# A change to a kernel

A Trainium2 kernel in raw Bass for eight cores. Each change is traced through the code before it is run; then its result is given, and at the end why.

## The inputs

From the reference program:

~~~python
kernel_name = 'mk_recurrent_d1_jaxref_2048_3717c6'
~~~

The reference program's inputs, by name, type and shape, before any split over the cores:

~~~text
L0_attn_x: float32 [4, 4096, 2048]
L0_attn_nu_log: float32 [256]
L0_attn_theta_log: float32 [256]
L0_attn_B_re: float32 [256, 2048]
L0_attn_B_im: float32 [256, 2048]
L0_attn_C_re: float32 [2048, 256]
L0_attn_C_im: float32 [2048, 256]
L0_attn_D: float32 [2048]
L0_ffn_w_router: float32 [2048]
L0_ffn_b_router: float32 []
L0_ffn_norm1_w: float32 [2048]
L0_ffn_wv: float32 [2048, 2048]
L0_ffn_bv: float32 [2048]
L0_ffn_wo: float32 [2048, 2048]
L0_ffn_norm2_w: float32 [2048]
L0_ffn_w_gate: float32 [2048, 5632]
L0_ffn_w_up: float32 [2048, 5632]
L0_ffn_w_down: float32 [5632, 2048]
~~~

## The kernel

This version passes the check below. Parts that the changes do not touch are left out, as marked.

~~~python
import numpy as np
import contextlib
import concourse.bass as bass
import concourse.mybir as mybir
from concourse.bass_utils import run_bass_kernel_spmd
F32 = mybir.dt.float32
BF16 = mybir.dt.bfloat16
U8 = mybir.dt.uint8
AL = mybir.AluOpType
AF = mybir.ActivationFunctionType
D = 2048
NK = 16
T = 2048
TS = 1024
NSUB = 2
FFC = 44
NG = 2
NR = 5
NWT = 32 + 2 * FFC + 3 * NK
L = 512
NCH = T // L
INV_D = float(np.float32(1.0 / D))
TWOPI = float(np.float32(2 * np.pi))
PI = float(np.pi)
C_NU, C_TH, C_MAG, C_COS, C_SIN = 0, 2, 4, 6, 8
C_S1, C_S2 = 10, 12
C_SW = 14
C_GR, C_GIM = 16, 18
C_BS = 20
C_T1, C_GAM = 24, 26
C_WR, C_WI = 28, 30
STARTS = [2, 5, 8, 11, 14, 16, 18, 20]
def stream_tile(w):
    if w < 64:
        return w % 32
    return 32 + (w - 64) % (NWT - 32)
def w_p3(s, e):
    return 32 * s + e
def w_p4(s, d):
    return 32 * s + NK + d
def w_p5(s, j):
    return 64 + (NWT - 32) * s + 2 * j
def w_p6(s, d):
    return 64 + (NWT - 32) * s + 2 * FFC + 3 * d
def unit_bank(u):
    return u % 4 if u < 32 else (u - 32) % 6
def gu_pair(s, n):
    return n % 3 if s == 0 else (n + 2) % 4
def dn_bank(d):
    return 4 if d % 2 == 0 else 0
def hsq_no(s, d):
    return 32 + NK * s + d
def u_units(c):
    return 3 * c if c < NCH else 3 * NCH + 2 * (c - NCH)
def build_nc():
    nc = bass.Bass("TRN2", target_bir_lowering=False)
    xT = nc.dram_tensor("xT", [D, T], F32, kind="ExternalInput")
    xNB = nc.dram_tensor("xNB", [D, T], F32, kind="ExternalInput")
    wst = nc.dram_tensor("wst", [NWT, 128, 2048], F32, kind="ExternalInput")
    Bcat = nc.dram_tensor("Bcat", [128, NK * 512], F32, kind="ExternalInput")
    vparams = nc.dram_tensor("vparams", [128, 64], F32, kind="ExternalInput")
    router_w = nc.dram_tensor("router_w", [128, 16], F32, kind="ExternalInput")
    lru_in = nc.dram_tensor("lru_in", [128, 4], F32, kind="ExternalInput")
    brouter = nc.dram_tensor("brouter", [128, 1], F32, kind="ExternalInput")
    cmask = nc.dram_tensor("cmask", [128, 1], F32, kind="ExternalInput")
    out_d = nc.dram_tensor("out", [D, T], F32, kind="ExternalOutput")
    hsp = nc.dram_tensor("hspill", [D, T], F32)
    rowsp = nc.dram_tensor("rowspill", [2 * NSUB, TS], F32)
    masksp = nc.dram_tensor("maskspill", [NSUB, TS], U8)
    m_bc = nc.alloc_sbuf_tensor("m_bc", [128, T], F32)
    r_bc = nc.alloc_sbuf_tensor("r_bc", [128, T], F32)
    rr1_bc = nc.alloc_sbuf_tensor("rr1_bc", [128, T], F32)
    mask_bc = nc.alloc_sbuf_tensor("mask_bc", [128, T], U8)
    Hbf = nc.alloc_sbuf_tensor("Hbf", [128, 4 * T], BF16)
    vp = nc.alloc_sbuf_tensor("vp", [128, 64], F32)
    small = nc.alloc_sbuf_tensor("small", [128, 32], F32)
    ones_f = nc.alloc_sbuf_tensor("ones_f", [128, 128], F32)
    ones_bf = nc.alloc_sbuf_tensor("ones_bf", [128, 128], BF16)
    negones_bf = nc.alloc_sbuf_tensor("negones_bf", [128, 1], BF16)
    cmask_sb = nc.alloc_sbuf_tensor("cmask_sb", [128, 1], F32)
    br_sb = nc.alloc_sbuf_tensor("br_sb", [128, 1], F32)
    sw_sb = nc.alloc_sbuf_tensor("sw_sb", [128, 16], F32)
    tm = nc.alloc_sbuf_tensor("tm", [128, 80], F32)
    tm_mask = nc.alloc_sbuf_tensor("tm_mask", [128, 8], U8)
    arena = nc.alloc_sbuf_tensor("arena", [128, 164 * 256], F32)
    arena_bf = arena.ap().bitcast(BF16)
    def arF(off_kb, cols):
        return arena[:, off_kb * 256:off_kb * 256 + cols]
    def arB(off_kb, cols):
        return arena_bf[:, off_kb * 512:off_kb * 512 + cols]
    ps = [nc.alloc_psum_tensor("ps%d" % i, [128, 512], F32) for i in range(8)]
    x0 = [arF(4 * k, TS) for k in range(NK)]
    v_pl = [arB(2 * e, TS) for e in range(NK)]
    h2_pl = [arB(32 + 2 * k, TS) for k in range(NK)]
    h1_pl = [arB(64 + 2 * k, TS) for k in range(NK)]
    ff_pl = [arB(2 * j if j < 16 else 96 + 2 * (j - 16) if j < 28 else 64 + 2 * (j - 28), TS)
             for j in range(FFC)]
    xl = [arF(96, TS), arF(100, TS)]
    hr0 = [arF(104, TS), arF(108, TS)]
    accS, accR = arF(104, TS), arF(108, TS)
    rowQ, rowR = arF(112, TS), arF(116, TS)
    xh = [arF(120 + 4 * i, TS) for i in range(4)]
    hsq = [arB(136, TS), arB(138, TS)]
    gx = [arF(136, 512), arF(138, 512)]
    t5 = [arF(140, 512), arF(142, 512)]
    ring = [arB(144 + 4 * i, 2048) for i in range(NR)]
    rms2 = [rr1_bc[:, s * TS:(s + 1) * TS] for s in range(NSUB)]
    hr1 = rr1_bc[:, 0:TS]
    tab = arF(112, 4 * L)
    Rre = [tab[:, 2 * g * L:(2 * g + 1) * L] for g in range(NG)]
    Rim = [tab[:, (2 * g + 1) * L:(2 * g + 2) * L] for g in range(NG)]
    tA, tB = arF(96, 256), arF(97, 256)
    bcat = arB(64, NK * 512)
    up_all = arF(80, 4 * L)
    upl = [up_all[:, i * L:(i + 1) * L] for i in range(4)]
    cpl = [arF(88 + 2 * i, L) for i in range(4)]
    pT = [rr1_bc[:, 0:L], rr1_bc[:, L:2 * L]]
    xc = [arB(120, NK * L), arB(96, NK * L)]
    sqr = [arB(24 + i, L) for i in range(8)]
    nbm, nbr = arF(136, L), arF(138, L)
    xc_buf = [0, 1, 0, 1, 0, 0, 0, 0]
    xc_use = [1, 1, 2, 2, 3, 4, 5, 6]
    es = contextlib.ExitStack()
    def sem(name):
        return es.enter_context(nc.semaphore(name))
    small_in = sem("small_in")
    x0_in = [sem("x0_in%d" % i) for i in range(NK)]
    xl_in = [sem("xl_in0"), sem("xl_in1")]
    xh_in = [sem("xh_in%d" % i) for i in range(4)]
    hr_in = [sem("hr_in0"), sem("hr_in1"), sem("hr_in2")]
    x6_in = [sem("x6_in0"), sem("x6_in1")]
    h6_in = [sem("h6_in0"), sem("h6_in1")]
    w_in = [sem("w_in%d" % i) for i in range(NR)]
    b_in = sem("b_in")
    xc_in = [sem("xc_in0"), sem("xc_in1")]
    tm_in = sem("tm_in")
    row_out = sem("row_out")
    bc_in = sem("bc_in")
    spilled = [sem("spilled%d" % i) for i in range(4)]
    spilled_x0 = sem("spilled_x0")
    stored = [sem("stored0"), sem("stored1")]
    ones_set = sem("ones_set")
    act_set = sem("act_set")
    dve_set = sem("dve_set")
    s2_mm = sem("s2_mm")
    s2_ev = sem("s2_ev")
    acc_rdy = sem("acc_rdy")
# ... lines 148 to 155 left out
    xl_sub = sem("xl_sub")
    h1_rdy = sem("h1_rdy")
    p_mm = sem("p_mm")
    p_ev = sem("p_ev")
    v_rdy = sem("v_rdy")
    hsq_rdy = sem("hsq_rdy")
    hsq_mm = sem("hsq_mm")
    rms_dve = sem("rms_dve")
# ... lines 164 to 180 left out
    ps_free = sem("ps_free")
    sel_rdy = sem("sel_rdy")
    g_rdy = sem("g_rdy")
    ep_done = sem("ep_done")
    def smc(c, w=1):
        return small[:, c:c + w]
    def tensor(E):
        def weights(w):
            E.wait_ge(w_in[w % NR], 16 * (w // NR + 1))
            return ring[w % NR]
        def square_sum(n, bank, first, last):
            E.wait_ge(hsq_rdy, n + 1)
            for q in range(2):
                mm = E.matmul(ps[bank + q][:, :], ones_bf[:, :], hsq[n % 2][:, q * 512:(q + 1) * 512],
                              start=first, stop=last)
            mm.then_inc(hsq_mm, 1)
        def x_sum(s):
            E.wait_ge(acc_rdy, s + 1)
            for q in range(2):
                E.matmul(ps[6 + q][:, :], ones_f[:, :], accS[:, q * 512:(q + 1) * 512],
                         start=True, stop=True).then_inc(sm_mm, 1)
        def u_pair(c, pr):
            buf = xc[xc_buf[c]]
            E.wait_ge(xc_in[xc_buf[c]], 64 * xc_use[c])
            E.wait_ge(u_ev, u_units(c) + (1 if c < NCH else 0) + pr)
            for i in range(2):
                for k in range(NK):
                    p = k * 512 + (pr + 2 * i) * 128
                    mm = E.matmul(ps[6 + i][:, :], bcat[:, p:p + 128], buf[:, k * L:(k + 1) * L],
                                  start=k == 0, stop=k == NK - 1)
            mm.then_inc(u_mm, 1)
        def nb_sums(c):
            buf = xc[xc_buf[c]]
            E.wait_ge(xc_in[xc_buf[c]], 64 * xc_use[c])
            E.wait_ge(u_ev, u_units(c))
            for k in range(NK):
                E.matmul(ps[6][:, :], ones_bf[:, :], buf[:, k * L:(k + 1) * L], start=k == 0, stop=k == NK - 1)
            for k in range(NK):
                E.wait_ge(nsq_rdy, NK * c + k + 1)
                mm = E.matmul(ps[7][:, :], ones_bf[:, :], sqr[k % 8], start=k == 0, stop=k == NK - 1)
                if k < NK - 1:
                    mm.then_inc(nsq_mm, 1)
            mm.then_inc(u_mm, 1)
        def b_sums():
            E.wait_ge(b_in, 16)
            for pl in range(4):
                for k in range(NK):
                    p = k * 512 + pl * 128
                    mm = E.matmul(ps[6][:, pl:pl + 1], bcat[:, p:p + 128], negones_bf[:, :],
                                  start=k == 0, stop=k == NK - 1)
            mm.then_inc(bs_mm, 1)
# ... lines 232 to 236 left out
        for k in range(NK):
            E.wait_ge(x0_in[k], 16)
            for q in range(2):
                mm = E.matmul(ps[2 + q][0:1, :], sw_sb[:, k:k + 1], x0[k][:, q * 512:(q + 1) * 512],
                              start=k == 0, stop=k == NK - 1)
            if k == NK - 1:
# ... lines 243 to 246 left out
        for s in range(NSUB):
            for e in range(NK):
                wt = weights(w_p3(s, e))
                for q in range(2):
# ... lines 251 to 253 left out
                    if u >= 4:
                        E.wait_ge(p_ev, u - 3 if s == 0 else u - 5)
                    for k in range(NK):
                        if e == 0 and q == 0:
                            E.wait_ge(h1_rdy, NK * s + k + 1)
                        mm = E.matmul(ps[unit_bank(u)][:, :], wt[:, k * 128:(k + 1) * 128],
                                      h1_pl[k][:, q * 512:(q + 1) * 512], start=k == 0, stop=k == NK - 1)
# ... lines 261 to 265 left out
                if s == 1 and e < 2:
                    square_sum(hsq_no(0, NK - 2 + e), 6, False, e == 1)
            for d in range(NK):
                wt = weights(w_p4(s, d))
                for q in range(2):
                    u = 64 * s + 32 + 2 * d + q
                    if s == 0 and d == 0:
                        E.wait_ge(p_ev, u - 3)
                    elif s == 0 and d == 2:
                        E.wait_ge(row_cp, 3)
                    else:
                        E.wait_ge(p_ev, u - 5)
                    for e in range(NK):
                        if d == 0:
# ... lines 280 to 292 left out
                if d >= 2:
                    if d == 2 and s == 0:
                        E.wait_ge(row_cp, 4)
                    elif d == 2:
                        E.wait_ge(rms_dve, 1)
                    square_sum(hsq_no(s, d - 2), 6, d == 2, False)
        for s in range(NSUB):
            for j in range(FFC):
                wg = weights(w_p5(s, j))
                if j == 0:
                    E.wait_ge(h2_rdy, NK * (s + 1))
                for q in range(2):
                    n = 2 * j + q
                    bank = 2 * gu_pair(s, n)
                    if s == 0 and n < 3:
                        E.wait_ge(p_ev, 124 + 2 * n)
                    elif s == 0:
                        E.wait_ge(ff_rdy, n - 2)
                    elif n < 2:
                        E.wait_ge(ps_free, 29 + n)
                    elif n < 4:
                        E.wait_ge(ps_free, 29 + n)
                    else:
                        E.wait_ge(ff_rdy, 2 * FFC + n - 3)
                    for k in range(NK):
                        mm = E.matmul(ps[bank][:, :], wg[:, k * 128:(k + 1) * 128],
                                      h2_pl[k][:, q * 512:(q + 1) * 512], start=k == 0, stop=k == NK - 1)
                    mm.then_inc(g_mm, 1)
                if s == 0 and j == 0:
                    square_sum(hsq_no(1, NK - 2), 6, False, False)
                    square_sum(hsq_no(1, NK - 1), 6, False, True)
                if s == 0 and j == 1:
                    E.wait_ge(rms_dve, 2)
                    b_sums()
                if s == 0 and j in STARTS[:NCH]:
                    if j == STARTS[0]:
                        E.wait_ge(bs_ev, 1)
                    nb_sums(STARTS.index(j))
                if s == 0 and j - 1 in STARTS:
                    u_pair(STARTS.index(j - 1), 1)
                wu = weights(w_p5(s, j) + 1)
                for q in range(2):
                    bank = 2 * gu_pair(s, 2 * j + q) + 1
# ... lines 336 to 338 left out
                    mm.then_inc(up_mm, 1)
                if s == 0 and j in STARTS:
                    u_pair(STARTS.index(j), 0)
            for d in range(NK):
                b0 = dn_bank(d)
                for q in range(2):
                    if d >= 2:
                        E.wait_ge(ps_free, 32 * s + 2 * (d - 2) + q + 1)
                    elif d == 0:
                        E.wait_ge(ff_rdy, 2 * FFC * s + 2 * FFC - 1 if s == 0 else 4 * FFC - 2)
                    else:
# ... lines 350 to 369 left out
    def vector(E):
# ... lines 371 to 394 left out
        def mean_of(s):
            for q in range(2):
                cc = s * TS + q * 512
                E.wait_ge(sm_mm, 2 * s + q + 1)
                mm = E.tensor_single_scalar(m_bc[:, cc:cc + 512], ps[6 + q][:, :], INV_D, AL.mult)
            mm.then_inc(m_rdy, 1)
            E.drain()
        M, Q, R = tm[:, 0:8], tm[:, 8:16], tm[:, 16:24]
# ... lines 403 to 423 left out
        def token_mask(s):
            E.wait_ge(tm_root, s + 1)
            E.tensor_tensor(t1, t1, rc, AL.mult)
            E.drain()
            E.tensor_scalar(tm_mask[:, :], t1, br_sb[:, 0:1], 0.0, AL.add, AL.is_gt).then_inc(tm_msk, 1)
        def h1_sub(s, k):
            if s == 0:
                E.tensor_tensor(x0[k], x0[k], m_bc[:, 0:TS], AL.subtract).then_inc(xl_sub, 1)
            else:
                E.wait_ge(xl_in[k % 2], 16 * (NK // 2 + k // 2 + 1))
                E.tensor_tensor(xl[k % 2], xl[k % 2], m_bc[:, TS:2 * TS], AL.subtract).then_inc(xl_sub, 1)
        def rms_of(s):
            E.wait_ge(hsq_mm, hsq_no(s, NK))
            for q in range(2):
                E.tensor_scalar(rms2[s][:, q * 512:(q + 1) * 512], ps[6 + q][:, :], INV_D, 1e-6, AL.mult, AL.add)
            E.drain()
            E.reciprocal(rms2[s][:, 0:512], rms2[s][:, 0:512])
            E.reciprocal(rms2[s][:, 512:1024], rms2[s][:, 512:1024])
            E.drain().then_inc(rms_dve, 1)
        def h2_scale(s, i):
            if s == 1:
                E.wait_ge(hr_in[2], 16 * (i + 1))
                E.tensor_tensor(hr1, hr1, rms2[1], AL.mult).then_inc(h2_tt, 1)
                return
            buf = hr0[i % 2]
            src = x0[NK - 1 - i] if i < 8 else buf
            if i >= 8:
                E.wait_ge(hr_in[i % 2], 16 * ((i - 8) // 2 + 1))
            elif i >= 2:
                E.wait_ge(h2_rdy, i - 1)
            E.tensor_tensor(buf, src, rms2[0], AL.mult).then_inc(h2_tt, 1)
        def table_level(t):
            g, n = t % 2, 2 << (t // 2)
            re, im = Rre[g], Rim[g]
            pre, pim, t1 = smc(C_S1 + g), smc(C_S2 + g), smc(C_T1 + g)
            if t < 2:
                E.memset(re[:, 0:1], 1.0)
                E.memset(im[:, 0:1], 0.0)
                E.tensor_copy(re[:, 1:2], smc(C_COS + g))
                E.tensor_single_scalar(im[:, 1:2], smc(C_SIN + g), -1.0, AL.mult)
                E.drain()
            a, b, c, d = re[:, n - 1:n], im[:, n - 1:n], re[:, 1:2], im[:, 1:2]
            E.tensor_tensor(pre, a, c, AL.mult)
            E.tensor_tensor(t1, b, d, AL.mult)
            E.tensor_tensor(pim, a, d, AL.mult)
            E.drain()
            E.tensor_tensor(pre, pre, t1, AL.subtract)
            E.drain()
            E.tensor_tensor(t1, b, c, AL.mult)
            E.drain()
            E.tensor_tensor(pim, pim, t1, AL.add)
            E.drain()
            sA, sB = tA[:, 0:n], tB[:, 0:n]
            E.tensor_single_scalar(sA, re[:, 0:n], pre, AL.mult)
            E.tensor_single_scalar(sB, im[:, 0:n], pim, AL.mult)
            E.drain()
            E.tensor_tensor(re[:, n:2 * n], sA, sB, AL.subtract)
            E.drain()
            E.tensor_single_scalar(sA, re[:, 0:n], pim, AL.mult)
            E.tensor_single_scalar(sB, im[:, 0:n], pre, AL.mult)
            E.drain()
            E.tensor_tensor(im[:, n:2 * n], sA, sB, AL.add)
            E.drain()
        re_end, im_end = slice(L - 1, 4 * L, 2 * L), slice(2 * L - 1, 4 * L, 2 * L)
        re_one, im_one = slice(1, 4 * L, 2 * L), slice(L + 1, 4 * L, 2 * L)
        def chunk_turn():
            a, b, c, d = tab[:, re_end], tab[:, im_end], tab[:, re_one], tab[:, im_one]
            E.tensor_tensor(smc(C_WR, 2), a, c, AL.mult)
            E.tensor_tensor(smc(C_S1, 2), b, d, AL.mult)
            E.tensor_tensor(smc(C_WI, 2), a, d, AL.mult)
            E.tensor_tensor(smc(C_S2, 2), b, c, AL.mult)
            E.drain()
            E.tensor_tensor(smc(C_WR, 2), smc(C_WR, 2), smc(C_S1, 2), AL.subtract)
            E.tensor_tensor(smc(C_WI, 2), smc(C_WI, 2), smc(C_S2, 2), AL.add)
            E.drain()
            E.tensor_single_scalar(smc(C_WI, 2), smc(C_WI, 2), -1.0, AL.mult)
            E.drain()
        def nb_var_of(c):
            E.wait_ge(u_mm, u_units(c) + 1)
            E.tensor_single_scalar(nbm, ps[6][:, :], INV_D, AL.mult)
            E.drain()
            E.tensor_tensor(pT[0], nbm, nbm, AL.mult)
            E.drain()
            E.scalar_tensor_tensor(nbr, ps[7][:, :], INV_D, pT[0], AL.mult, AL.subtract).then_inc(u_ev, 1)
            E.drain()
            E.tensor_single_scalar(nbr, nbr, 1e-5, AL.add)
            E.drain()
            E.reciprocal(nbr, nbr)
            E.drain().then_inc(nb_var, 1)
# ... lines 513 to 525 left out
        def turn(g):
            ur, ui, cr, ci = upl[2 * g], upl[2 * g + 1], cpl[2 * g], cpl[2 * g + 1]
            E.tensor_tensor(pT[0], ur, Rre[g], AL.mult)
            E.tensor_tensor(cr, ui, Rim[g], AL.mult)
            E.tensor_tensor(pT[1], ur, Rim[g], AL.mult)
            E.tensor_tensor(ci, ui, Rre[g], AL.mult)
            E.drain()
            E.tensor_tensor(cr, pT[0], cr, AL.subtract)
            E.tensor_tensor(ci, pT[1], ci, AL.add)
            E.drain()
# ... lines 536 to 555 left out
        def turn_back(c, g):
            gr, gi = upl[2 * g], upl[2 * g + 1]
            cc = (c % NCH) * L
            hr = Hbf[:, 2 * g * T + cc:2 * g * T + cc + L]
            hi = Hbf[:, (2 * g + 1) * T + cc:(2 * g + 1) * T + cc + L]
            E.scalar_tensor_tensor(cpl[0], gr, smc(C_GAM + g), Rre[g], AL.mult, AL.mult)
            E.scalar_tensor_tensor(cpl[1], gi, smc(C_GAM + g), Rim[g], AL.mult, AL.mult)
            E.scalar_tensor_tensor(cpl[2], gi, smc(C_GAM + g), Rre[g], AL.mult, AL.mult)
            E.scalar_tensor_tensor(cpl[3], gr, smc(C_GAM + g), Rim[g], AL.mult, AL.mult)
            E.drain()
            E.tensor_tensor(hr, cpl[0], cpl[1], AL.add)
            E.tensor_tensor(hi, cpl[3], cpl[2], AL.subtract)
            E.drain()
# ... lines 569 to 574 left out
        for k in range(NK):
            E.wait_ge(x0_in[k], 16)
            if k == 0:
                continue
            E.tensor_tensor(accS, x0[0] if k == 1 else accS, x0[k], AL.add)
            E.drain()
            if k % 2 == 1 and k < 9:
# ... lines 582 to 591 left out
        for s in range(NSUB):
            c0 = s * TS
            for e in range(NK):
                if s == 1 and e == 0:
                    E.wait_ge(bc_in, 96)
                for q in range(2):
                    n = 32 * s + 2 * e + q
                    u = 64 * s + 2 * e + q
                    cc = c0 + q * 512
                    E.wait_ge(p_mm, u + 1)
                    if n >= 2:
                        E.wait_ge(v_rdy, n - 1)
                    E.tensor_tensor(t5[q], ps[unit_bank(u)][:, :], rr1_bc[:, cc:cc + 512],
                                    AL.mult).then_inc(p_ev, 1)
                if s == 0:
                    E.wait_ge(xl_in[e % 2], 16 * (e // 2 + 1))
                    if e == 0:
                        E.tensor_copy(accS, xl[0])
                        E.tensor_single_scalar(accR, xl[0], sw_sb[:, 0:1], AL.mult).then_inc(st_acc, 1)
                    else:
                        E.tensor_tensor(accS, accS, xl[e % 2], AL.add)
                        E.scalar_tensor_tensor(accR, xl[e % 2], sw_sb[:, e:e + 1], accR,
                                               AL.mult, AL.add).then_inc(st_acc, 1)
                    E.drain()
                if s == 1 and e == 2:
                    rms_of(0)
                    E.wait_ge(rms_rdy, 1)
                if s == 1 and e >= 4:
                    table_level(e - 4)
                    h2_scale(0, e - 4)
            if s == 0:
                E.sem_inc(acc_rdy, 1)
            for d in range(NK):
                u = 64 * s + 32 + 2 * d
                if s == 0 and d == 1:
                    mean_of(1)
                if s == 0 and d >= 8:
                    xt = x0[d]
                else:
                    n = d if s == 0 else 8 + d
                    xt = xh[n % 4]
                    E.wait_ge(xh_in[n % 4], 16 * (n // 4 + 1))
                    E.tensor_tensor(xt, xt, m_bc[:, c0:c0 + TS], AL.subtract)
                    E.drain()
                E.tensor_tensor(xt, xt, r_bc[:, c0:c0 + TS], AL.mult)
                E.drain()
                for q in range(2):
                    E.wait_ge(p_mm, u + q + 1)
                    E.tensor_tensor(xt[:, q * 512:(q + 1) * 512], xt[:, q * 512:(q + 1) * 512],
                                    ps[unit_bank(u + q)][:, :], AL.add).then_inc(p_ev, 1)
                if s == 0 and d >= 1:
                    h1_sub(1, d - 1)
                    if d == NK - 1:
                        h1_sub(1, d)
                    if d == 6:
                        token_var(1)
                    if d == 8:
                        token_mask(1)
                if s == 1 and d < 4:
                    h2_scale(0, 12 + d)
                    table_level(12 + d)
                if s == 1 and d == 4:
                    chunk_turn()
        for s in range(NSUB):
            c0 = s * TS
            for j in range(FFC):
                if s == 0 and j in STARTS[:NCH]:
                    nb_var_of(STARTS.index(j))
                for q in range(2):
                    n = 2 * FFC * s + 2 * j + q
                    E.wait_ge(silu_rdy, n + 1)
                    E.wait_ge(up_mm, n + 1)
                    E.tensor_tensor(ff_pl[j][:, q * 512:(q + 1) * 512], t5[q],
                                    ps[2 * gu_pair(s, 2 * j + q) + 1][:, :], AL.mult).then_inc(ff_rdy, 1)
                    if s == 0 and q == 0 and j - 1 in STARTS:
                        turn(1)
                    if s == 0 and q == 0 and j - 2 in STARTS[NCH:]:
                        turn_back(STARTS.index(j - 2), 0)
                if s == 0 and j == 0:
                    rms_of(1)
                if s == 0 and j == 1:
                    E.wait_ge(bs_mm, 1)
                    for pl in range(4):
                        E.tensor_copy(smc(C_BS + [0, 2, 1, 3][pl]), ps[6][:, pl:pl + 1])
                    E.drain().then_inc(bs_ev, 1)
                if s == 0 and j - 1 in STARTS:
                    scan(STARTS.index(j - 1))
                if s == 0 and j - 2 in STARTS[NCH:]:
                    turn_back(STARTS.index(j - 2), 1)
                    if j - 2 == STARTS[-1]:
                        E.sem_inc(h_made, 1)
                if s == 0 and j in STARTS:
                    u_out(STARTS.index(j), 0)
                    turn(0)
                    u_out(STARTS.index(j), 1)
            for d in range(NK):
                b0 = dn_bank(d)
                n = NK * s + d
                x6, h6 = xh[d % 2], xh[2 + d % 2]
                if s == 0 and d >= 1 and d <= 8:
                    if d == 1:
# ... lines 693 to 696 left out
                for q in range(2):
                    cs = slice(q * 512, (q + 1) * 512)
                    cc = c0 + q * 512
                    E.tensor_tensor(gx[q], x6[:, cs], m_bc[:, cc:cc + 512], AL.subtract)
                E.drain()
                for q in range(2):
                    cc = c0 + q * 512
                    E.tensor_tensor(gx[q], gx[q], r_bc[:, cc:cc + 512], AL.mult)
                E.drain()
                for q in range(2):
                    cs = slice(q * 512, (q + 1) * 512)
                    cc = c0 + q * 512
                    E.wait_ge(dn_mm, 6 * (NK * s + d) + 3 * q + 3)
                    E.tensor_tensor(h6[:, cs], h6[:, cs], ps[b0 + q][:, :], AL.add)
                    E.scalar_tensor_tensor(t5[q], gx[q], vp[:, d:d + 1], ps[b0 + 2 + q][:, :],
                                           AL.mult, AL.add).then_inc(ps_free, 1)
                    E.drain()
                    E.copy_predicated(gx[q], mask_bc[:, cc:cc + 512], h6[:, cs]).then_inc(sel_rdy, 1)
                    E.wait_ge(g_rdy, 32 * s + 2 * d + q + 1)
                    E.tensor_tensor(t5[q], t5[q], gx[q], AL.mult)
# ... lines 717 to 720 left out
    def scalar(E):
        def decay_part(step):
            if step == 0:
# ... lines 724 to 729 left out
                E.drain().then_inc(act_set, 1)
            elif step == 1:
                E.wait_ge(dve_set, 1)
                E.activation(smc(C_MAG, 2), smc(C_MAG, 2), AF.Exp, bias=0.0, scale=1.0)
# ... lines 734 to 736 left out
                E.drain()
            elif step == 2:
                E.wait_ge(dve_set, 2)
                E.activation(smc(C_GAM, 2), smc(C_GAM, 2), AF.Sqrt, bias=0.0, scale=1.0).then_inc(act_set, 1)
                E.copy(smc(C_S1, 2), smc(C_TH, 2)).then_inc(act_set, 1)
            else:
# ... lines 743 to 745 left out
                E.drain().then_inc(act_set, 1)
        def square(n, src):
            if n >= 2:
                E.wait_ge(hsq_mm, n - 1)
            E.activation(hsq[n % 2], src, AF.Square, bias=0.0, scale=1.0).then_inc(hsq_rdy, 1)
        def rows_out(row, bank):
            E.copy(row[0:1, 0:512], ps[bank][0:1, :])
            E.copy(row[0:1, 512:1024], ps[bank + 1][0:1, :]).then_inc(row_cp, 1)
        def token_root(s):
            E.wait_ge(tm_var, s + 1)
            E.activation(tm[:, 56:72], tm[:, 56:72], AF.Sqrt, bias=0.0, scale=1.0).then_inc(tm_root, 1)
        def h1_scale(s, k):
            E.wait_ge(xl_sub, NK * s + k + 1)
            if s == 1:
                E.wait_ge(p_mm, 32)
            E.activation(h1_pl[k], x0[k] if s == 0 else xl[k % 2], AF.Identity, bias=0.0,
                         scale=vp[:, 16 + k:16 + k + 1]).then_inc(h1_rdy, 1)
        def hr_load(s, i):
            if s == 0:
                k = NK - 1 - i
                E.wait_ge(spilled[k % 4], 16 * (k // 4 + 1))
                E.wait_ge(h2_rdy, i - 1)
                E.dma_start(out=hr0[i % 2], in_=hsp[k * 128:(k + 1) * 128, 0:TS]).then_inc(hr_in[i % 2], 16)
            else:
                E.wait_ge(spilled[i % 4], 16 * ((8 + i) // 4 + 1))
                E.wait_ge(h2_rdy, NK + i)
                E.dma_start(out=hr1, in_=hsp[i * 128:(i + 1) * 128, TS:2 * TS]).then_inc(hr_in[2], 16)
        def h2_cast(s, i):
            n = NK * s + i
            k = NK - 1 - i if s == 0 else i
            if s == 0 and i == 0:
                E.wait_ge(spilled_x0, 128)
            E.wait_ge(h2_tt, n + 1)
            E.activation(h2_pl[k], hr0[i % 2] if s == 0 else hr1, AF.Identity, bias=0.0,
                         scale=vp[:, 32 + k:32 + k + 1]).then_inc(h2_rdy, 1)
        def nb_square(c, k):
            n = NK * c + k
            buf = xc[xc_buf[c]]
            if k == 0:
                E.wait_ge(xc_in[xc_buf[c]], 64 * xc_use[c])
            if k >= 8:
                E.wait_ge(nsq_mm, (NK - 1) * c + k - 7)
            elif c >= 1:
                E.wait_ge(u_mm, u_units(c - 1) + 1)
            E.activation(sqr[k % 8], buf[:, k * L:(k + 1) * L], AF.Square, bias=0.0, scale=1.0).then_inc(nsq_rdy, 1)
        E.dma_start(out=small[:, 0:4], in_=lru_in.ap()).then_inc(small_in, 16)
        E.dma_start(out=sw_sb[:, :], in_=router_w.ap()).then_inc(small_in, 16)
        E.dma_start(out=vp[:, :], in_=vparams.ap()).then_inc(small_in, 16)
        E.dma_start(out=br_sb[:, :], in_=brouter.ap()).then_inc(small_in, 16)
        E.dma_start(out=cmask_sb[:, :], in_=cmask.ap()).then_inc(small_in, 16)
        E.wait_ge(small_in, 80)
        for k in range(NK):
            if k % 2 == 0 and k < 8:
                decay_part(k // 2)
            E.wait_ge(x0_in[k], 16)
            square(k, x0[k])
        E.wait_ge(r_mm, 1)
        rows_out(rowR, 2)
# ... lines 804 to 809 left out
        for s in range(NSUB):
            for e in range(NK):
                for q in range(2):
                    u = 64 * s + 2 * e + q
                    E.wait_ge(p_ev, u + 1)
                    E.activation(v_pl[e][:, q * 512:(q + 1) * 512], t5[q], AF.Identity,
                                 bias=vp[:, 48 + e:48 + e + 1], scale=1.0).then_inc(v_rdy, 1)
                if s == 0:
                    E.wait_ge(xl_in[e % 2], 16 * (e // 2 + 1))
                    square(NK + e, xl[e % 2])
                if s == 1 and e == 2:
                    E.wait_ge(rms_dve, 1)
# ... lines 822 to 826 left out
            for d in range(NK):
                if s == 0 and d == 1:
                    E.wait_ge(hsq_mm, 2 * NK)
                    rows_out(rowQ, 4)
                if s == 0 and d == 2:
                    E.wait_ge(r_mm, 2)
                    rows_out(rowR, 6)
                E.wait_ge(p_ev, 64 * s + 32 + 2 * d + 2)
                square(hsq_no(s, d), x0[d] if s == 0 and d >= 8 else xh[d % 4])
                if s == 0 and d >= 1:
                    h1_scale(1, d - 1)
                    if d == NK - 1:
                        h1_scale(1, d)
                    if d == 7:
                        token_root(1)
# ... lines 842 to 845 left out
        for s in range(NSUB):
            for j in range(FFC):
                for q in range(2):
                    n = 2 * FFC * s + 2 * j + q
                    E.wait_ge(g_mm, n + 1)
                    if j >= 1:
                        E.wait_ge(ff_rdy, n - 1)
                    elif s == 1:
                        E.wait_ge(ep_done, 31 + q)
                    E.activation(t5[q], ps[2 * gu_pair(s, 2 * j + q)][:, :], AF.Silu, bias=0.0,
                                 scale=1.0).then_inc(silu_rdy, 1)
                if s == 0 and j == 0:
                    E.wait_ge(rms_dve, 2)
                    E.activation(rms2[1], rms2[1], AF.Sqrt, bias=0.0, scale=1.0).then_inc(rms_rdy, 1)
                if s == 0 and j in STARTS[:NCH]:
                    c = STARTS.index(j)
                    for k in range(8, NK):
                        nb_square(c, k)
                    E.wait_ge(nb_var, c + 1)
                    E.activation(nbr, nbr, AF.Sqrt, bias=0.0, scale=1.0).then_inc(nb_root, 1)
                if s == 0 and j + 1 in STARTS[:NCH]:
                    for k in range(8):
                        nb_square(STARTS.index(j + 1), k)
            if s == 0:
                hr_load(1, 0)
# ... lines 871 to 881 left out
    def sync(E):
        def rows_of(t, k, s):
            return t[k * 128:(k + 1) * 128, s * TS:(s + 1) * TS]
        def xl_load(n):
            if n >= NK + 2:
                E.wait_ge(h1_rdy, n - 1)
            elif n >= 2:
                E.wait_ge(st_acc, n - 1)
                E.wait_ge(hsq_rdy, NK + n - 1)
            E.dma_start(out=xl[n % 2], in_=rows_of(xT, n % NK, 1)).then_inc(xl_in[n % 2], 16)
        def xh_load(n):
            if n >= 4:
                E.wait_ge(spilled[n % 4], 16 * (n // 4))
                E.wait_ge(hsq_rdy, (hsq_no(0, n - 4) if n < 12 else hsq_no(1, n - 12)) + 1)
            E.dma_start(out=xh[n % 4], in_=rows_of(xT, n if n < 8 else n - 8, 0 if n < 8 else 1)
                        ).then_inc(xh_in[n % 4], 16)
        def to_tokens(s):
            E.wait_ge(m_rdy, s + 1)
            E.wait_ge(row_cp, 2 * s + 2)
            E.dma_start(out=tm[:, 0:8], in_=m_bc[0:1, s * TS:(s + 1) * TS]).then_inc(tm_in, 16)
            E.dma_start(out=tm[:, 8:16], in_=rowQ[0:1, :]).then_inc(tm_in, 16)
            E.dma_start(out=tm[:, 16:24], in_=rowR[0:1, :]).then_inc(tm_in, 16)
        def to_rows(s):
            E.wait_ge(tm_root, s + 1)
            for i in range(2):
                E.dma_start(out=rowsp[2 * s + i].rearrange("(p j) -> p j", j=8),
                            in_=tm[:, 56 + 8 * i:64 + 8 * i]).then_inc(row_out, 16)
            E.wait_ge(tm_msk, s + 1)
            E.dma_start(out=masksp[s].rearrange("(p j) -> p j", j=8), in_=tm_mask[:, :]).then_inc(row_out, 16)
            E.wait_ge(row_out, 48 * (s + 1))
            cs = slice(s * TS, (s + 1) * TS)
            E.dma_start(out=rr1_bc[:, cs], in_=rowsp[2 * s + 1:2 * s + 2, :].broadcast_to([128, TS])
                        ).then_inc(bc_in, 16)
            E.dma_start(out=r_bc[:, cs], in_=rowsp[2 * s:2 * s + 1, :].broadcast_to([128, TS])
                        ).then_inc(bc_in, 16)
            E.dma_start(out=mask_bc[:, cs], in_=masksp[s:s + 1, :].broadcast_to([128, TS])).then_inc(bc_in, 16)
        for k in range(NK):
            E.dma_start(out=x0[k], in_=rows_of(xT, k, 0)).then_inc(x0_in[k], 16)
        for n in range(2):
            xl_load(n)
        for n in range(3):
            xh_load(n)
        to_tokens(0)
        to_rows(0)
        for n in range(2, NK + 2):
            xl_load(n)
        for s in range(NSUB):
            for d in range(NK):
                if s == 0 and d < 8:
                    xh_load(d + 3)
                elif s == 1 and d + 11 < 24:
                    xh_load(d + 11)
                E.wait_ge(p_ev, 64 * s + 32 + 2 * d + 2)
                if s == 0 and d >= 8:
                    E.dma_start(out=rows_of(hsp, d, s), in_=x0[d]).then_inc(spilled_x0, 16)
                else:
                    E.dma_start(out=rows_of(hsp, d, s), in_=xh[d % 4]).then_inc(spilled[d % 4], 16)
                if s == 0 and d == 4:
                    to_tokens(1)
                if s == 0 and d == 9:
                    to_rows(1)
                if s == 0 and d >= 1 and d + 1 < NK:
                    xl_load(NK + d + 1)
        def x6_load(s, d):
            if NK * s + d >= 2:
                E.wait_ge(ep_done, 2 * (NK * s + d - 2) + 2)
            E.dma_start(out=xh[d % 2], in_=rows_of(xT, d, s)).then_inc(x6_in[d % 2], 16)
        def h6_load(s, d):
            n = NK * s + d
            if n >= 2:
                E.wait_ge(stored[d % 2], 16 * (n // 2))
            E.dma_start(out=xh[2 + d % 2], in_=rows_of(hsp, d, s)).then_inc(h6_in[d % 2], 16)
        E.wait_ge(u_mm, u_units(2 * NCH))
        for i in range(4):
            E.wait_ge(spilled[i], 16 * 6)
        E.wait_ge(spilled_x0, 16 * 8)
        for n in range(2):
            x6_load(0, n)
            h6_load(0, n)
        for n in range(2 * NK):
            s, d = n // NK, n % NK
            E.wait_ge(ep_done, 2 * n + 2)
            E.dma_start(out=rows_of(out_d, d, s), in_=xh[2 + d % 2]).then_inc(stored[d % 2], 16)
            if n + 2 < 2 * NK:
                x6_load((n + 2) // NK, (n + 2) % NK)
# ... lines 967 to 969 left out
    def gpsimd(E):
        def b_load():
            E.wait_ge(p_mm, 96)
            E.dma_start(out=bcat, in_=Bcat.ap()).then_inc(b_in, 16)
        def chunk_load(c):
            buf = xc[xc_buf[c]].rearrange("p (k t) -> p k t", k=NK)
            src = (xNB if c < NCH else xT).ap().rearrange("(k p) t -> p k t", p=128)
            if c == 0:
                for i in range(4):
                    E.wait_ge(spilled[i], 16 * 6)
                E.wait_ge(hsq_rdy, 64)
            elif c == 1:
                E.wait_ge(h2_rdy, NK)
            elif c < 5:
                E.wait_ge(u_mm, u_units(c - 1))
            else:
                E.wait_ge(u_mm, u_units(c))
            cc = (c % NCH) * L
            for i in range(4):
                E.dma_start(out=buf[:, 4 * i:4 * i + 4, :],
                            in_=src[:, 4 * i:4 * i + 4, cc:cc + L]).then_inc(xc_in[xc_buf[c]], 16)
        for w in range(64 + 2 * (NWT - 32)):
            if w >= NR:
                used = w - NR
                i = (used - 64) % (NWT - 32)
                s = (used - 64) // (NWT - 32)
                if used < 64:
                    E.wait_ge(p_mm, 2 * used + 2)
                elif i < 2 * FFC:
                    E.wait_ge(up_mm if i % 2 else g_mm, 2 * (FFC * s + i // 2) + 2)
                else:
                    d, t = (i - 2 * FFC) // 3, (i - 2 * FFC) % 3
                    E.wait_ge(dn_mm, 6 * (NK * s + d) + 3 + t + 1)
                if used == w_p4(1, 8):
                    b_load()
                if used == w_p4(1, 15):
                    chunk_load(1)
                    chunk_load(0)
                for c in range(2, 2 * NCH):
                    if used == w_p5(0, STARTS[c - 2 if c < 5 else c - 1] + 1) + 1:
                        chunk_load(c)
            E.dma_start(out=ring[w % NR], in_=wst[stream_tile(w)]).then_inc(w_in[w % NR], 16)
    with nc.Block() as block:
        block.tensor(tensor)
# ... lines 1014 to 1017 left out
    es.close()
    return nc
_CACHE = {}
def _pack_inputs(inputs):
# ... lines 1022 to 1044 left out
    def col16(v):
        return np.ascontiguousarray(np.asarray(v, f32).reshape(NK, 128).T)
    vparams = np.zeros((128, 64), f32)
    vparams[:, 0:16] = col16(inputs["L0_attn_D"])
# ... lines 1049 to 1065 left out
        m.update(xT=xs, xNB=xnb, cmask=cm)
        in_maps.append(m)
    return in_maps
def kernel(**inputs):
    in_maps = _pack_inputs(inputs)
    if "nc" not in _CACHE:
        _CACHE["nc"] = build_nc()
    nc = _CACHE["nc"]
    res = run_bass_kernel_spmd(nc, in_maps, core_ids=list(range(8)))
    out = np.empty((4, 4096, D), np.float32)
    for c in range(8):
        b, half = c // 2, c % 2
        out[b, half * T:(half + 1) * T, :] = res.results[c]["out"].T
    return out
~~~

## The check

Each version is built for the chip and then run in the instruction-level simulator with its race detector on. The run must end, and the outputs must be finite and agree with the reference within bounds. A version can fail by a data race, a semaphore race, a deadlock, NaN or inf, wrong values, a read of memory that it has not written, or a refusal by the build. The simulator fills memory that was never written with NaN and refuses most reads of bytes that still belong to an earlier tile.

## Change 1, to the kernel above

~~~diff
--- before.py
+++ after.py
@@ -29,7 +29,7 @@
 C_BS = 20
 C_T1, C_GAM = 24, 26
 C_WR, C_WI = 28, 30
-STARTS = [2, 5, 8, 11, 14, 16, 18, 20]
+STARTS = [3, 6, 9, 12, 14, 16, 19, 21]
 def stream_tile(w):
     if w < 64:
         return w % 32
@@ -48,6 +48,10 @@
     return n % 3 if s == 0 else (n + 2) % 4
 def dn_bank(d):
     return 4 if d % 2 == 0 else 0
+def xh_no(s, d):
+    if s == 0:
+        return d if d < 8 else None
+    return None if d in (4, 5) else 8 + d if d < 4 else 6 + d
 def hsq_no(s, d):
     return 32 + NK * s + d
 def u_units(c):
@@ -109,7 +113,7 @@
     tab = arF(112, 4 * L)
     Rre = [tab[:, 2 * g * L:(2 * g + 1) * L] for g in range(NG)]
     Rim = [tab[:, (2 * g + 1) * L:(2 * g + 2) * L] for g in range(NG)]
-    tA, tB = arF(96, 256), arF(97, 256)
+    tA, tB = arF(136, 256), arF(137, 256)
     bcat = arB(64, NK * 512)
     up_all = arF(80, 4 * L)
     upl = [up_all[:, i * L:(i + 1) * L] for i in range(4)]
@@ -132,12 +136,13 @@
     h6_in = [sem("h6_in0"), sem("h6_in1")]
     w_in = [sem("w_in%d" % i) for i in range(NR)]
     b_in = sem("b_in")
-    xc_in = [sem("xc_in0"), sem("xc_in1")]
+    xc_in = [[sem("xc_in%d%d" % (b, i)) for i in range(4)] for b in range(2)]
     tm_in = sem("tm_in")
     row_out = sem("row_out")
     bc_in = sem("bc_in")
     spilled = [sem("spilled%d" % i) for i in range(4)]
     spilled_x0 = sem("spilled_x0")
+    spilled_xl = [sem("spilled_xl0"), sem("spilled_xl1")]
     stored = [sem("stored0"), sem("stored1")]
     ones_set = sem("ones_set")
     act_set = sem("act_set")
@@ -184,6 +189,14 @@
     ep_done = sem("ep_done")
     def smc(c, w=1):
         return small[:, c:c + w]
+    def o_tile(s, d):
+        if xh_no(s, d) is None:
+            return x0[d] if s == 0 else xl[d % 2]
+        return xh[xh_no(s, d) % 4]
+    def spill_sem(s, d):
+        if xh_no(s, d) is None:
+            return (spilled_x0, 128) if s == 0 else (spilled_xl[d % 2], 16)
+        return spilled[xh_no(s, d) % 4], 16 * (xh_no(s, d) // 4 + 1)
     def tensor(E):
         def weights(w):
             E.wait_ge(w_in[w % NR], 16 * (w // NR + 1))
@@ -201,19 +214,21 @@
                          start=True, stop=True).then_inc(sm_mm, 1)
         def u_pair(c, pr):
             buf = xc[xc_buf[c]]
-            E.wait_ge(xc_in[xc_buf[c]], 64 * xc_use[c])
             E.wait_ge(u_ev, u_units(c) + (1 if c < NCH else 0) + pr)
             for i in range(2):
                 for k in range(NK):
+                    if i == 0 and k % 4 == 0:
+                        E.wait_ge(xc_in[xc_buf[c]][k // 4], 16 * xc_use[c])
                     p = k * 512 + (pr + 2 * i) * 128
                     mm = E.matmul(ps[6 + i][:, :], bcat[:, p:p + 128], buf[:, k * L:(k + 1) * L],
                                   start=k == 0, stop=k == NK - 1)
             mm.then_inc(u_mm, 1)
         def nb_sums(c):
             buf = xc[xc_buf[c]]
-            E.wait_ge(xc_in[xc_buf[c]], 64 * xc_use[c])
             E.wait_ge(u_ev, u_units(c))
             for k in range(NK):
+                if k % 4 == 0:
+                    E.wait_ge(xc_in[xc_buf[c]][k // 4], 16 * xc_use[c])
                 E.matmul(ps[6][:, :], ones_bf[:, :], buf[:, k * L:(k + 1) * L], start=k == 0, stop=k == NK - 1)
             for k in range(NK):
                 E.wait_ge(nsq_rdy, NK * c + k + 1)
@@ -321,7 +336,7 @@
                 if s == 0 and j == 0:
                     square_sum(hsq_no(1, NK - 2), 6, False, False)
                     square_sum(hsq_no(1, NK - 1), 6, False, True)
-                if s == 0 and j == 1:
+                if s == 0 and j == 2:
                     E.wait_ge(rms_dve, 2)
                     b_sums()
                 if s == 0 and j in STARTS[:NCH]:
@@ -617,20 +632,23 @@
                     rms_of(0)
                     E.wait_ge(rms_rdy, 1)
                 if s == 1 and e >= 4:
-                    table_level(e - 4)
                     h2_scale(0, e - 4)
+                if s == 1 and e >= 3:
+                    for t in range(2 * (e - 3), 2 * (e - 2)) if e < 6 else [e]:
+                        table_level(t)
             if s == 0:
                 E.sem_inc(acc_rdy, 1)
             for d in range(NK):
                 u = 64 * s + 32 + 2 * d
                 if s == 0 and d == 1:
                     mean_of(1)
-                if s == 0 and d >= 8:
-                    xt = x0[d]
-                else:
-                    n = d if s == 0 else 8 + d
-                    xt = xh[n % 4]
-                    E.wait_ge(xh_in[n % 4], 16 * (n // 4 + 1))
+                xt = o_tile(s, d)
+                n = xh_no(s, d)
+                if s == 1 or n is not None:
+                    if n is None:
+                        E.wait_ge(xl_in[d % 2], 16 * NK + 16)
+                    else:
+                        E.wait_ge(xh_in[n % 4], 16 * (n // 4 + 1))
                     E.tensor_tensor(xt, xt, m_bc[:, c0:c0 + TS], AL.subtract)
                     E.drain()
                 E.tensor_tensor(xt, xt, r_bc[:, c0:c0 + TS], AL.mult)
@@ -649,7 +667,6 @@
                         token_mask(1)
                 if s == 1 and d < 4:
                     h2_scale(0, 12 + d)
-                    table_level(12 + d)
                 if s == 1 and d == 4:
                     chunk_turn()
         for s in range(NSUB):
@@ -669,7 +686,7 @@
                         turn_back(STARTS.index(j - 2), 0)
                 if s == 0 and j == 0:
                     rms_of(1)
-                if s == 0 and j == 1:
+                if s == 0 and j == 2:
                     E.wait_ge(bs_mm, 1)
                     for pl in range(4):
                         E.tensor_copy(smc(C_BS + [0, 2, 1, 3][pl]), ps[6][:, pl:pl + 1])
@@ -763,11 +780,11 @@
         def hr_load(s, i):
             if s == 0:
                 k = NK - 1 - i
-                E.wait_ge(spilled[k % 4], 16 * (k // 4 + 1))
+                E.wait_ge(*spill_sem(0, k))
                 E.wait_ge(h2_rdy, i - 1)
                 E.dma_start(out=hr0[i % 2], in_=hsp[k * 128:(k + 1) * 128, 0:TS]).then_inc(hr_in[i % 2], 16)
             else:
-                E.wait_ge(spilled[i % 4], 16 * ((8 + i) // 4 + 1))
+                E.wait_ge(*spill_sem(1, i))
                 E.wait_ge(h2_rdy, NK + i)
                 E.dma_start(out=hr1, in_=hsp[i * 128:(i + 1) * 128, TS:2 * TS]).then_inc(hr_in[2], 16)
         def h2_cast(s, i):
@@ -781,8 +798,8 @@
         def nb_square(c, k):
             n = NK * c + k
             buf = xc[xc_buf[c]]
-            if k == 0:
-                E.wait_ge(xc_in[xc_buf[c]], 64 * xc_use[c])
+            if k % 4 == 0:
+                E.wait_ge(xc_in[xc_buf[c]][k // 4], 16 * xc_use[c])
             if k >= 8:
                 E.wait_ge(nsq_mm, (NK - 1) * c + k - 7)
             elif c >= 1:
@@ -832,7 +849,7 @@
                     E.wait_ge(r_mm, 2)
                     rows_out(rowR, 6)
                 E.wait_ge(p_ev, 64 * s + 32 + 2 * d + 2)
-                square(hsq_no(s, d), x0[d] if s == 0 and d >= 8 else xh[d % 4])
+                square(hsq_no(s, d), o_tile(s, d))
                 if s == 0 and d >= 1:
                     h1_scale(1, d - 1)
                     if d == NK - 1:
@@ -889,12 +906,17 @@
                 E.wait_ge(st_acc, n - 1)
                 E.wait_ge(hsq_rdy, NK + n - 1)
             E.dma_start(out=xl[n % 2], in_=rows_of(xT, n % NK, 1)).then_inc(xl_in[n % 2], 16)
-        def xh_load(n):
+        def xh_load(s, d):
+            n = xh_no(s, d)
+            if n is None:
+                E.wait_ge(h1_rdy, 2 * NK)
+                E.dma_start(out=xl[d % 2], in_=rows_of(xT, d, s)).then_inc(xl_in[d % 2], 16)
+                return
             if n >= 4:
+                prev = [(t, k) for t in range(2) for k in range(NK) if xh_no(t, k) == n - 4][0]
                 E.wait_ge(spilled[n % 4], 16 * (n // 4))
-                E.wait_ge(hsq_rdy, (hsq_no(0, n - 4) if n < 12 else hsq_no(1, n - 12)) + 1)
-            E.dma_start(out=xh[n % 4], in_=rows_of(xT, n if n < 8 else n - 8, 0 if n < 8 else 1)
-                        ).then_inc(xh_in[n % 4], 16)
+                E.wait_ge(hsq_rdy, hsq_no(*prev) + 1)
+            E.dma_start(out=xh[n % 4], in_=rows_of(xT, d, s)).then_inc(xh_in[n % 4], 16)
         def to_tokens(s):
             E.wait_ge(m_rdy, s + 1)
             E.wait_ge(row_cp, 2 * s + 2)
@@ -919,29 +941,37 @@
             E.dma_start(out=x0[k], in_=rows_of(xT, k, 0)).then_inc(x0_in[k], 16)
         for n in range(2):
             xl_load(n)
-        for n in range(3):
-            xh_load(n)
+        for d in range(3):
+            xh_load(0, d)
         to_tokens(0)
         to_rows(0)
         for n in range(2, NK + 2):
             xl_load(n)
         for s in range(NSUB):
             for d in range(NK):
-                if s == 0 and d < 8:
-                    xh_load(d + 3)
-                elif s == 1 and d + 11 < 24:
-                    xh_load(d + 11)
-                E.wait_ge(p_ev, 64 * s + 32 + 2 * d + 2)
-                if s == 0 and d >= 8:
-                    E.dma_start(out=rows_of(hsp, d, s), in_=x0[d]).then_inc(spilled_x0, 16)
-                else:
-                    E.dma_start(out=rows_of(hsp, d, s), in_=xh[d % 4]).then_inc(spilled[d % 4], 16)
+                if s == 0 and d < 5:
+                    xh_load(0, d + 3)
+                elif s == 0 and d < 8:
+                    xh_load(1, d - 5)
+                elif s == 1 and d < 5:
+                    xh_load(1, [3, 6, 7, 8, 9][d])
+                elif s == 1 and 7 <= d < NK - 3:
+                    xh_load(1, d + 3)
+                if s == 1 or d < 8:
+                    E.wait_ge(p_ev, 64 * s + 32 + 2 * d + 2)
+                    E.dma_start(out=rows_of(hsp, d, s), in_=o_tile(s, d)).then_inc(spill_sem(s, d)[0], 16)
                 if s == 0 and d == 4:
                     to_tokens(1)
                 if s == 0 and d == 9:
                     to_rows(1)
                 if s == 0 and d >= 1 and d + 1 < NK:
                     xl_load(NK + d + 1)
+            if s == 0:
+                E.wait_ge(p_ev, 64)
+                for d in range(NK - 1, 7, -1):
+                    E.dma_start(out=rows_of(hsp, d, s), in_=x0[d]).then_inc(spilled_x0, 16)
+                xh_load(1, 4)
+                xh_load(1, 5)
         def x6_load(s, d):
             if NK * s + d >= 2:
                 E.wait_ge(ep_done, 2 * (NK * s + d - 2) + 2)
@@ -952,9 +982,9 @@
                 E.wait_ge(stored[d % 2], 16 * (n // 2))
             E.dma_start(out=xh[2 + d % 2], in_=rows_of(hsp, d, s)).then_inc(h6_in[d % 2], 16)
         E.wait_ge(u_mm, u_units(2 * NCH))
-        for i in range(4):
-            E.wait_ge(spilled[i], 16 * 6)
-        E.wait_ge(spilled_x0, 16 * 8)
+        for d in range(NK):
+            E.wait_ge(*spill_sem(0, d))
+            E.wait_ge(*spill_sem(1, d))
         for n in range(2):
             x6_load(0, n)
             h6_load(0, n)
@@ -975,11 +1005,14 @@
             buf = xc[xc_buf[c]].rearrange("p (k t) -> p k t", k=NK)
             src = (xNB if c < NCH else xT).ap().rearrange("(k p) t -> p k t", p=128)
             if c == 0:
-                for i in range(4):
-                    E.wait_ge(spilled[i], 16 * 6)
+                for d in range(12, 16):
+                    E.wait_ge(*spill_sem(1, d))
                 E.wait_ge(hsq_rdy, 64)
             elif c == 1:
                 E.wait_ge(h2_rdy, NK)
+                E.wait_ge(hsq_rdy, 64)
+                E.wait_ge(*spill_sem(1, 4))
+                E.wait_ge(*spill_sem(1, 5))
             elif c < 5:
                 E.wait_ge(u_mm, u_units(c - 1))
             else:
@@ -987,7 +1020,7 @@
             cc = (c % NCH) * L
             for i in range(4):
                 E.dma_start(out=buf[:, 4 * i:4 * i + 4, :],
-                            in_=src[:, 4 * i:4 * i + 4, cc:cc + L]).then_inc(xc_in[xc_buf[c]], 16)
+                            in_=src[:, 4 * i:4 * i + 4, cc:cc + L]).then_inc(xc_in[xc_buf[c]][i], 16)
         for w in range(64 + 2 * (NWT - 32)):
             if w >= NR:
                 used = w - NR
@@ -1000,11 +1033,12 @@
                 else:
                     d, t = (i - 2 * FFC) // 3, (i - 2 * FFC) % 3
                     E.wait_ge(dn_mm, 6 * (NK * s + d) + 3 + t + 1)
-                if used == w_p4(1, 8):
+                if used == w_p4(1, 14):
                     b_load()
-                if used == w_p4(1, 15):
+                if used == w_p5(0, 0):
+                    chunk_load(0)
+                if used == w_p5(0, 2):
                     chunk_load(1)
-                    chunk_load(0)
                 for c in range(2, 2 * NCH):
                     if used == w_p5(0, STARTS[c - 2 if c < 5 else c - 1] + 1) + 1:
                         chunk_load(c)
~~~

### Trace

1. The hunks in order:
 - `STARTS` moves to [3,6,9,12,14,16,19,21].
 - `xh_no` is a new numbering for xh loads (22 instead of 24).
 - `tA, tB` move from arena KiB 96/97 to 136/137.
 - `xc_in` becomes 2×4 semaphores, and `spilled_xl` is added.
 - `o_tile` and `spill_sem` are helpers.
 - `u_pair`, `nb_sums` and `nb_square` wait per quarter chunk.
 - `b_sums` and the `C_BS` copy move from j=1 to j=2.
 - Table levels move to e=3..15.
 - Tiles (1,4) and (1,5) move from xh to xl.
 - `hr_load` and `square` use the helpers.
 - `xh_load` and the sync loop are reordered. x0 spills come in one batch after `p_ev` 64.
 - `chunk_load(0)`, `chunk_load(1)` and `b_load` get new gates and places.

2. `tA, tB` at 136..138 KiB coincide with `hsq[0]` (136..138). Can a square or its matmul still use it? Vector calls `rms_of(0)` at s=1, e=2. It waits `hsq_mm` for `hsq_no(0,16)` = 48, so squares 0..47 are written and consumed. The first table level is at e=3. Square 48 is written by scalar after `p_ev` ≥ 64+32+2 = 98. Vector raises that in the d loop, after e=15, and each level ends in `E.drain()`. Both sides are ordered. `t5` begins at 140, so it is untouched.

3. The levels by hand: e=3 gives 0,1; e=4 gives 2,3; e=5 gives 4,5; e=6..15 give 6..15. All 16 run once and in order. The last has n = 2<<7 = 256, which fits the 256 columns. The table sits at 112..120 over `rowQ`/`rowR`. At s=1, e=0 vector has already waited `bc_in` 96, and sync's rr1/mask broadcasts come after `tm_root` and `tm_msk` of subtile 1, hence after the token work that used the rows. The wait on `tm_in` is in the partly omitted `token_var`; the one-step advance from e=4 to e=3 stays after it in vector order. `chunk_turn` is still later, at d=4.

4. xl as home of (1,4) and (1,5): is it still read? The load waits `h1_rdy` ≥ 32, meaning `h1_scale(1,15)` has completed, so every vector subtract and scalar read of xl is over. Each `xl_in` semaphore has taken 16 loads of 16 = 256 by then; vector waits 16*16+16 = 272, met only by the new load. Earlier waits peak at 256 and precede it. The former tA/tB tenant of 96..98 is gone, and `hr0` begins at 104. Closed.

5. xh numbering: (0,0..7) are 0..7, (1,0..3) are 8..11, (1,6..15) are 12..21. Sync issues 0..2, then 3..7 at d=0..4, and 8..10 at d=5..7. In s=1 it issues 11..15 at d=0..4 and 16..21 at d=7..12.
 - n=8 at s=0, d=5: waits `spilled[0]` ≥ 32; (0,4) was spilled at d=4.
 - n=12 at s=1, d=1: predecessor (1,0), spilled at d=0, value 48.
 - n=16 at d=7: predecessor (1,6), spilled at d=6.
 - n=21 at d=12: predecessor (1,11), spilled at d=11.
 No load waits on a spill issued later on the same queue. `hsq_rdy` with `prev` covers scalar's read. Vector's wait for n=12 is `xh_in[0]` ≥ 64, the fourth load of slot 0. The counts agree.

6. Sync loop without the `p_ev` wait for s=0, d≥8: do the remaining items stay ordered? `xl_load(n)` carries its own `h1_rdy` ≥ n-1; for n=31 that is 30, the reader of n=29. `to_rows(1)` at d=9 needs vector through d=8, which needs `xl_load(23)`, issued at d=6. No cycle. The batch waits `p_ev` 64, after the last vector write to x0, and makes 8×16 = 128 on `spilled_x0`. Scalar's `h2_cast(0,0)` waits 128 before h2_pl overwrites x0[8..15]. The following `h1_rdy` 32 needs only scalar's d=15.

7. Spill waits: slots 0 and 1 each hold six spills (n=20, 21: 96); slots 2 and 3 hold five (n=18, 19: 80). `chunk_load(0)` overwrites 120..136 after (1,12)..(1,15) reach exactly those totals and after `hsq_rdy` 64. `hr_load(1,4)` uses `spilled_xl[0]` 16; i=6 uses 64. The final h6 gate loops over all tiles.

8. `chunk_load(1)` writes 96..112. It waits `h2_rdy` 16 for hr0, `hsq_rdy` 64 and both xl spills for xl. That covers vector, scalar and DMA users. Gating weight 68 gives g_mm ≥ 6 at j=2; chunk 1 is first needed at j=5 by scalar, so nothing circular arises. `chunk_load(0)` at used=64 needs g_mm ≥ 2. Its `hsq_rdy` 64 needs square 63, which needs `hsq_mm` 62, satisfied by tensor's d=15. Closed.

9. Quarter semaphores: every chunk adds one 16 to each of four. Buffer 0 uses 1..6 and buffer 1 uses 1..2, matching `16 * xc_use[c]`. `k // 4` matches the DMA's `4*i:4*i+4`. The second plane reuses data awaited in plane 0 on the same engine. The next load of a buffer waits `u_mm` of its last `u_pair`, which also follows scalar's squares through `nsq_rdy`.

10. `b_load` at used=62 still waits `p_mm` ≥ 96 and in fact 126, so h1_pl[0..7] under bcat is dead. `b_sums` at j=2 follows `rms_dve` 2; `bs_ev` is raised at vector j=2 and awaited by tensor at j=3. Bank 6 passes in order.

11. New STARTS against ff_pl. `sqr` is 24..32 KiB, the same bytes as ff_pl[12..15], and chunk 3 now starts at j=12. Does vector write ff_pl[12] over live squares? At j=12 `nb_var_of(3)` precedes the ff loop and waits `u_mm` ≥ 10, the completion of `nb_sums(3)`, which read all sixteen squares. There is no fifth normalised chunk, so the bytes are free then.
 Chunk 3's xc[1] is last read at j=13; ff_pl[16] at 96 is written at j=16 after a later `up_mm`, and the Trainium skill states that matmuls complete in program order.
 The last `turn_back(7,1)` is at j=23 and reads the table; ff_pl[24] at 112 is written at j=24 on the same engine after a drain.

12. Later chunk loads: c=2 at up j=4 needs `u_mm` 3, given by `u_pair(0,1)` before up j=4. c=5 at up j=15 needs 14, from `u_pair(4,1)`, and is used at j=16. c=7 at j=20 is used at j=21. No circular wait. Gap 12→14: `scan(3)` at j=13 precedes `u_out(4,0)` at j=14 on vector. The inner lines of `scan` and `u_out` are left out and unchanged.

13. The riskiest new accesses are ff_pl[12] over `sqr`, closed by `E.wait_ge(u_mm, u_units(c) + 1)`, and tA over `hsq[0]`, closed by the `hsq_mm` 48 wait and the later `p_ev`. No fault was found, so the forecast is a pass; the omitted lines leave the remaining doubt.

Verdict before the run: it passes the check (chance of passing: 86 in 100).

### Result

The version passed the check. It also gave the right result on a Trainium2 chip.

## Why change 1 passed

A near version deadlocked:

~~~text
DeadlockException: Deadlock detected!
simulate(): machine quiescent with 5 timeline(s) still parked — deadlock:
  Core 0: SP waits for an instruction of its own.
  Core 0: SP is stuck at I-17396 (EventSemaphore, just before kernel.py:919): spilled0 (Sem147) is 48 and must be >= 64. SP I-17400 (DMACopy, kernel.py:962) would add 16, but comes 4 instructions after this wait, on the same engine; 2 more instructions would add to it.
  Core 0: DVE is stuck at I-13888 (EventSemaphore, just before kernel.py:652): xh_in3 (Sem122) is 48 and must be >= 64. SP I-17413 (DMACopy, kernel.py:919) would add 16, but comes 17 instructions after I-17396, where SP is stuck.
[cut]
~~~

From that version to this one:

~~~diff
--- before.py
+++ after.py
@@ -954,8 +954,8 @@
                 elif s == 0 and d < 8:
                     xh_load(1, d - 5)
-                elif s == 1 and d < 3:
-                    xh_load(1, [3, 6, 7][d])
-                elif s == 1 and d < 12 and d not in (4, 5):
-                    xh_load(1, d + 5 if d < 4 else d + 4)
+                elif s == 1 and d < 5:
+                    xh_load(1, [3, 6, 7, 8, 9][d])
+                elif s == 1 and 7 <= d < NK - 3:
+                    xh_load(1, d + 3)
                 if s == 1 or d < 8:
                     E.wait_ge(p_ev, 64 * s + 32 + 2 * d + 2)
~~~

The likeliest break is the in-order SP loop, where xh reloads wait on spills that the same engine issues. The rule comes from the code: load n waits `E.wait_ge(spilled[n % 4], 16 * (n // 4))`, so the spill of n-4 must already have been issued by SP.

With d=4 and 5 in xl, (1,6) is n=12 and (1,10) is n=16. Load 16 therefore needs `spilled0` at 64, which is the spill of (1,6), issued at d=6.

The near version used `d + 4` from d=6, so it asked for (1,10) ahead of that spill in the same iteration. This fits the message: SP parked at 48 of 64, with the DMACopy that would add 16 coming 4 instructions later on the same engine.

Its list also never loads (1,9). d=3 gives 8 and d=6 gives 10. That tile is n=15 and needs `xh_in3` at 64, which is where DVE is parked. The named later SP copy is likely load 19, meant for (1,13).

The passing lines, `[3, 6, 7, 8, 9][d]` and `7 <= d < NK - 3` with `d + 3`, load 9 at d=4. They issue 16 to 21 at d=7 to 12, each one iteration after its predecessor's spill.

The trace in hindsight. The forecast was right. Step 5 decided it: n=16 at d=7, "predecessor (1,6), spilled at d=6", with 11 to 15 issued at d=0 to 4, which covers both failures of the near version. It works only samples; the unsampled loads 13 to 15 and 17 to 20 also hold on recount. Step 13 ranks `sqr` and tA reuse as riskiest, although the near run broke in step 5's lines. Steps 3 and 12 lean on `token_var`, `scan` and `u_out`, whose definitions are left out of the listing entirely (step 3 calls `token_var` only partly omitted); the pass settles that doubt for this check, and the chip result was right.

To carry over. When tiles are removed from a rotating buffer's numbering, recompute for every load which spill frees its slot, check that the same in-order engine issues that spill earlier, and check that every tile is loaded once.
